# A change to a kernel

A Trainium2 kernel in raw Bass. Each change is traced through the code before it is run; then its result is given, and at the end why.

## The inputs

From the reference program:

~~~python
kernel_name = 'mk_audio_tower_d1_tok_audfeat768_r4_c40f69'
~~~

The reference program's inputs, by name, type and shape:

~~~text
x: float32 [64, 256, 192]
L0_tok_Wq: float32 [8, 16]
L0_tok_bq: float32 [8]
L0_tok_Wkv: float32 [16, 16]
L0_tok_bkv: float32 [8]
L0_attn_Wq: float32 [192, 768]
L0_attn_Wk: float32 [192, 192]
L0_attn_Wv: float32 [192, 192]
L0_attn_Wo: float32 [768, 192]
L0_ffn_in_weight: float32 [768, 192]
L0_ffn_in_bias: float32 [768]
L0_ffn_out_weight: float32 [768, 192]
~~~

## The kernel

This version passes the check below. Parts that the changes do not touch are left out, as marked.

~~~python
from contextlib import ExitStack
import numpy as np
import concourse.bass as bass
from concourse import mybir
ALU = mybir.AluOpType
ACT = mybir.ActivationFunctionType
F32 = mybir.dt.float32
F32R = mybir.dt.float32r
BF16 = mybir.dt.bfloat16
AX_X = mybir.AxisListType.X
P = 128
D = 192
D2 = D - P
DP = 2 * P
T = 16
T2 = T // 2
# ... lines 17 to 24 stand in the diff
TOK_SCALE = float(np.float32(1.0) / np.sqrt(np.float32(D)))
# ... lines 26 to 39 stand in the diff
    cos, sin = np.cos(fr).astype(np.float32), np.sin(fr).astype(np.float32)
# ... lines 41 to 57 stand in the diff
        def sb(name, shape, dt=F32):
            return ctx.enter_context(nc.sbuf_tensor(name, shape, dt))
        def sem(name):
            return ctx.enter_context(nc.semaphore(name))
        RING = [ctx.enter_context(nc.psum_tensor(f"ring{a}", [P, 1536], F32)) for a in range(2)]
        B6 = ctx.enter_context(nc.psum_tensor("bank6", [P, 512], F32))
# ... lines 64 to 82 stand in the diff
        b_hid, wout_sb = sb("b_hid", [P, NM]), sb("wout_sb", [P, NM, D])
        x_sb = sb("x_sb", [P, 2, 2, D])
        x2_sb = sb("x2_sb", [P, 2, 2 * D2])
        qkT1, qT2, kT2 = sb("qkT1", [P, 2, DP]), sb("qT2", [P, 2, P]), sb("kT2", [P, P])
# ... lines 87 to 102 stand in the diff
        HH, HL = sb("HH", [P, 2, 2, P], F32R), sb("HL", [P, 2, 2, P], F32R)
        G, out_sb = sb("G", [P, NM, 2 * P]), sb("out_sb", [P, 2, D])
        s_const, s_w1, s_w2, s_w3 = sem("s_const"), sem("s_w1"), sem("s_w2"), sem("s_w3")
        s_scaled, s_bd, s_hi, s_lo, s_zero, s_warm = (
            sem(n) for n in ("s_scaled", "s_bd", "s_hi", "s_lo", "s_zero", "s_warm"))
        s_warm_exp, s_padded = sem("s_warm_exp"), sem("s_padded")
        pool_passed, dve_passed = sem("pool_passed"), sem("dve_passed")
        x_loaded = sem("x_loaded")
        qkT_mm, s_mm, aT_mm, h_mm = (sem(n) for n in ("qkT_mm", "s_mm", "aT_mm", "h_mm"))
        vq_mm = sem("vq_mm")
        tqk_out, s_masked, s_max = (sem(n) for n in ("tqk_out", "s_masked", "s_max"))
        t_exp, t_rcp, t_norm = sem("t_exp"), sem("t_rcp"), sem("t_norm")
# ... lines 115 to 126 stand in the diff
        spilled, filled = [sem("spilled_01"), sem("spilled_2")], [sem("filled_01"), sem("filled_2")]
        pv_mm, OT_out = sem("pv_mm"), sem("OT_out")
        y_mm, h2_out, h2_copied = sem("y_mm"), sem("h2_out"), sem("h2_copied")
        ln2_st, ln2_mv, ln2_ve, ln2_rs, hn_out = (
            sem(n) for n in ("ln2_st", "ln2_mv", "ln2_ve", "ln2_rs", "hn_out"))
        hT_mm, HH_out, HL_out = sem("hT_mm"), sem("HH_out"), sem("HL_out")
        hid_mm = sem("hid_mm")
        gelu_out = sem("gelu_out")
        ffn_mm, res_out, stored = sem("ffn_mm"), sem("res_out"), sem("stored")
# ... lines 136 to 138 left out
        def need(eng, s, value):
            if not isinstance(value, int) or value > 0:
                eng.wait_ge(s, value)
        def wait_apart(eng, passed, *waits):
            for s, v in waits:
                need(eng, s, v)
            eng.sem_inc(passed, 1)
# ... lines 146 to 155 left out
        def _(sp):
# ... lines 157 to 159 left out
            def load(n):
                for a in range(2):
                    rows = x_dram[bass.ds(2 * n + a, 1)].rearrange("o r i d -> (o r) i d")
                    sp.dma_start(x_sb[:, :, a, :], rows).then_inc(x_loaded, 16)
                    sp.dma_start(x2_sb[:, :, a * D2:(a + 1) * D2], rows[:, :, P:D]).then_inc(x_loaded, 16)
            def blocks_moved(a, q):
                for k, (s0, heads) in enumerate(PIECES):
                    c = slice(s0 * P, (s0 + heads) * P)
# ... lines 168 to 173 stand in the diff
                        sp.dma_start(ET[j * B32:(j + 1) * B32, a, c].rearrange("r (i e) -> r i e", i=NB),
# ... lines 175 to 184 left out
            def step(p, att, ffn, fin, more):
# ... lines 186 to 189 left out
                if att:
                    blocks_moved(0, p)
# ... lines 192 to 198 stand in the diff
            step(0, True, False, False, True)
# ... lines 200 to 208 left out
        def _(act):
# ... lines 210 to 212 left out
            for dst, src in ((win_raw[:, 0:HID], w_in1), (win_raw[:, HID:2 * HID], w_in2), (b_hid[:], b_in),
                             (wo_sb[:], wo.rearrange("(m r) d -> r m d", r=P)),
                             (wout_sb[:], w_out.rearrange("(m r) d -> r m d", r=P))):
                act.dma_start(dst, src).then_inc(s_w3, 16)
            act.wait_ge(s_w2, 16 * 2)
            nc.scalar.copy(WH1[:], w_raw1[:]).then_inc(s_hi, 1)
# ... lines 219 to 229 stand in the diff
                    for s in range(REP * g, REP * (g + 1)):
                        last = nc.scalar.activation(E[:, a, s * P:(s + 1) * P], RING[a][:, s * P:(s + 1) * P], ACT.Exp,
                                                    bias=m_neg[:, a, s:s + 1], accum_out=e_sum[:, a, s:s + 1])
                    last.then_inc(exp_out, 1)
                def heads_out(a, q):
                    for b, c in enumerate((slice(0, 512), slice(512, DQ))):
                        heads = (c.stop - c.start) // P
                        act.wait_ge(pv_mm, 4 * q + 2 * a + b + 1)
                        nc.scalar.copy(OT[:, a, c].rearrange("p (h i c) -> p h i c", h=heads, i=NB),
                                       RING[a][:, c].rearrange("p (i h c) -> p h i c", h=heads, i=NB)).then_inc(OT_out, 1)
                def tok_vq(i):
                    act.wait_ge(vq_mm, 2 * n + i + 1)
                    for k, (dst, bias) in enumerate(((t_v, bias_rows[:, 1:2]), (t_q, bias_sc[:]))):
                        r0 = (i ^ k) * (P // 2)
                        rows = slice(r0, r0 + P // 2)
                        nc.scalar.activation(dst[rows], TOK_VQ[i][rows].rearrange("p (a d) -> p a d", a=2),
                                             ACT.Identity, bias=bias[rows]).then_inc(vq_out, 1)
# ... lines 247 to 266 stand in the diff
                                             accum_out=t_sum[:, a:a + 1]).then_inc(t_exp, 1)
                    act.wait_ge(t_rcp, n + 1)
# ... lines 269 to 287 stand in the diff
                        nc.scalar.copy(F2S[:], win_raw[:, HID:2 * HID]).then_inc(s_hi, 1)
# ... lines 289 to 295 stand in the diff
            run(act, step)
        @block.gpsimd
        def _(pool):
# ... lines 299 to 301 left out
            def step(p, att, tok, ffn, fin):
                n = p + 1
                def rstd2(done, a):
                    wait_apart(pool, pool_passed, (ln2_mv, done))
                    nc.gpsimd.tensor_scalar(ve2[:, a:a + 1], mv2[:, a, 1:2], EPS, None, ALU.add).then_inc(ln2_ve, 1)
# ... lines 307 to 318 stand in the diff
                    pool.wait_ge(rcp_out, 6 * q + 3 * a + k + 1)
# ... lines 320 to 346 stand in the diff
            run(pool, step)
        @block.vector
        def _(dve):
# ... lines 350 to 367 left out
            def ffn_lo():
                dve.wait_ge(s_hi, 4)
                nc.vector.tensor_tensor(FL1[:], win_raw[:, 0:HID], FH1[:].bitcast(F32), ALU.subtract).then_inc(s_lo, 1)
                nc.vector.tensor_tensor(F2S[D2:P, :], win_raw[D2:P, HID:2 * HID], F2S[D2:P, :].bitcast(F32),
                                        ALU.subtract).then_inc(s_lo, 1)
            def stats(src, st, mv, a, s_st, s_mv, done):
                nc.vector.bn_stats(st[:, a, :], src[:, a, :]).then_inc(s_st, 1)
                wait_apart(dve, dve_passed, (s_st, done))
                nc.vector.bn_aggr(mv[:, a, :], st[:, a, :]).then_inc(s_mv, 1)
            def normalise(src, mean_var, rs, dst, a):
                nc.vector.tensor_scalar(dst[:, a, 0:D], src[:, a, :], mean_var[:, a, 0:1], rs[:, a:a + 1],
                                        ALU.subtract, ALU.mult)
                return nc.vector.tensor_scalar(dst[:, a, D:DP], src[:, a, P:D], mean_var[:, a, 0:1], rs[:, a:a + 1],
# ... lines 381 to 414 stand in the diff
                        dve.wait_ge(sc_mm, 6 * p + 3 * a + k + 1)
                        nc.vector.tensor_reduce(
                            m_neg[:, a, REP * g:REP * (g + 1)],
                            RING[a][:, 512 * g:512 * (g + 1)].rearrange("p (h k) -> p h k", k=P),
                            AX_X, ALU.max, negate=True).then_inc(max_out, 1)
# ... lines 420 to 429 left out
                def sums_inverted(a, k, q):
                    g = GROUPS[k]
                    dve.wait_ge(exp_out, 6 * q + 3 * a + k + 1)
                    own = slice(REP * g, REP * (g + 1))
# ... lines 434 to 440 stand in the diff
                def ffn_result():
                    dve.wait_ge(ffn_mm, 2 * (p - 1))
                    need(dve, stored, 32 * (p - 2))
                    dve.wait_ge(h2_copied, p - 1)
# ... lines 445 to 457 stand in the diff
                        dve.wait_ge(s_bd, 5)
                    nc.vector.tensor_tensor(qkT1[:], TOK_QK.rearrange("p (a c) -> p a c", a=2),
                                            bqk_row[:].rearrange("p (o c) -> p o c", o=1).broadcast_to([P, 2, DP]), ALU.add)
                    for a in range(2):
                        own = slice(a * D2, (a + 1) * D2)
# ... lines 463 to 470 stand in the diff
                    dve.wait_ge(s_mm, n + 1)
                    nc.vector.tensor_tensor(t_s[:], TOK_S.rearrange("p (a c) -> p a c", a=2),
                                            smask[:].rearrange("p (o c) -> p o c", o=1).broadcast_to([P, 2, P]),
                                            ALU.add).then_inc(s_masked, 1)
                    dve.wait_ge(s_masked, n + 1)
                    nc.vector.tensor_reduce(t_neg[:], t_s[:], AX_X, ALU.max, negate=True).then_inc(s_max, 1)
# ... lines 477 to 531 stand in the diff
                    need(dve, xT_mm, n)
                    for a in range(2):
                        normalise(h_next, mv1, rs1, xn, a).then_inc(xn_out, 1)
                if att:
                    sums_inverted(1, 1, p)
                    blocks_turned(1, 0, p)
                    sums_inverted(1, 2, p)
# ... lines 539 to 550 stand in the diff
            run(dve, step)
        @block.tensor
        def _(pe):
            def group(out_ap, terms):
                for i, (lhsT, rhs) in enumerate(terms):
                    last = nc.tensor.matmul(out_ap, lhsT, rhs, start=(i == 0), stop=(i == len(terms) - 1))
                return last
# ... lines 558 to 608 stand in the diff
                                                ((2, last_4[:, :, 0:2]), (2, last_4[:, :, 2:4])))):
                        pe.wait_ge(filled[b], 64 * (2 * q + a + 1))
# ... lines 611 to 626 stand in the diff
                            c = slice(m * P, (m + 1) * P)
# ... lines 628 to 650 left out
                def tok_vq():
                    need(pe, h2_out, 2 * p - 1)
                    for i, bank in enumerate(TOK_VQ):
                        nc.tensor.matmul(bank, bd_vqv[:, i:i + 2].rearrange("p b c -> p (b c)"),
                                         x_sb[:, i].rearrange("p a d -> p (a d)"), start=True, stop=True).then_inc(vq_mm, 1)
                def tok_scores():
                    if isinstance(p, int) and p == -1:
                        pe.wait_ge(s_padded, 2)
                    pe.wait_ge(tqk_out, n + 1)
                    pe.wait_ge(vq_out, 4 * n + 4)
                    for a in range(2):
                        last = group(TOK_S[:, a * P:(a + 1) * P], (
# ... lines 663 to 670 stand in the diff
                    for a in range(2):
                        last = nc.tensor.transpose(TOK_AT[:, a * P:(a + 1) * P], t_a[:, a, :], ident[:])
                    last.then_inc(aT_mm, 1)
                def tok_h():
                    pe.wait_ge(aT_out, n + 1)
                    for a in range(2):
                        last = nc.tensor.matmul(TOK_H[:, a * D:(a + 1) * D], t_aT[:, a, :], t_v[:, a, :],
                                                start=True, stop=True)
                    last.then_inc(h_mm, 1)
# ... lines 680 to 692 stand in the diff
                        for a in range(2):
                            last = nc.tensor.transpose(B7[:, (2 * c + a) * P:(2 * c + a + 1) * P],
                                                       hn[:, a, c * P:(c + 1) * P], ident[:])
                    last.then_inc(hT_mm, 1)
                def output(a, q):
# ... lines 698 to 708 left out
                    last.then_inc(y_mm, 1)
                if first == "tok":
                    pe.wait_ge(s_bd, 5)
                if first == "att":
                    pe.wait_ge(s_lo, 2)
# ... lines 714 to 752 stand in the diff
                    probs_v(0, p)
                if tok:
                    x_turned()
                if att:
                    output(0, p)
# ... lines 758 to 764 stand in the diff
        "w_tok": np.tile(np.concatenate([tok_Wq.T, tok_Wkv.T], axis=1), (P // T, 1)),
        "b_tok": np.tile(np.stack([tok_bq, tok_bkv], axis=1), (P // T2, 1)),
        "bq_row": np.tile(tok_bq[None, :], (P, P // T2)),
# ... lines 768 to 791 left out
~~~

## The check

Each version is built for the chip and then run in the instruction-level simulator with its race detector on. The run must end, and the outputs must be finite and agree with the reference within bounds. A version can fail by a data race, a semaphore race, a deadlock, NaN or inf, wrong values, a read of memory that it has not written, or a refusal by the build. The simulator fills memory that was never written with NaN and refuses most reads of bytes that still belong to an earlier tile.

## Change 1, to the kernel above

~~~diff
--- before.py
+++ after.py
@@ -17,8 +17,10 @@
 NH, NKV, HD = 12, 3, 64
 REP = NH // NKV
 DQ, DKV = NH * HD, NKV * HD
-BANKW = 384
-HALF = HD // 2
+NW = DQ + 2 * P + DKV
+V_COLS = slice(NW - DP, NW)
+V_OF = DP - DKV
+PROJ = (3, 0, 1, 2)
 HID = 768
 NM = HID // P
 SCALE = float(np.float32((HD * 4 / 12) ** -0.5))
@@ -26,14 +28,15 @@
 EPS = 1e-5
 HEADS = (0, 4, 1, 5, 2, 6, 3, 7, 8, 10, 9, 11)
 SLOT = {h: h if h < 8 else (8, 9, 10, 11)[h - 8] for h in range(NH)}
-SCORE_ORDER = (8, 4, 9, 5, 0, 6, 1, 7, 2, 10, 3, 11)
+SCORE_ORDER = (0, 4, 1, 5, 8, 6, 9, 7, 2, 10, 3, 11)
 BANK_ENDS = (7, 3, 11)
 GROUPS = (1, 0, 2)
-GELUS = (1, 0, 2)
 B32 = 32
 NB = P // B32
 PIECES = ((0, 8), (8, 4))
 NEG = -1e30
+HEAD_ROWS = [16 * r + i + 32 * u for r in range(2) for u in range(2) for i in range(16)]
+SWAP = [(i + 16) % 32 for i in range(32)]
 def const_tables():
     inv = (1.0 / np.power(np.float32(10000.0), np.arange(0, HD, 2, dtype=np.float32) / np.float32(HD))).astype(np.float32)
     fr = np.outer(np.arange(P, dtype=np.float32), inv).astype(np.float32)
@@ -41,17 +44,18 @@
     row = np.arange(P)
     token = (row + P // 2) % P
     blk = (token[:, None] // T2 == row[None, :] // T2)
+    def lanes(low, high, factor):
+        rows = (np.concatenate([low, high], 1)[token] * np.float32(factor)).astype(np.float32).T[HEAD_ROWS]
+        return np.concatenate([rows, rows], 0)
     return {
         "ident": np.eye(P, dtype=np.float32),
-        "rope_c": np.concatenate([cos, cos], 1)[token],
-        "rope_s": np.concatenate([sin, -sin], 1)[token],
-        "rope_qc": (np.concatenate([cos, cos], 1)[token] * np.float32(SCALE)).astype(np.float32),
-        "rope_qs": (np.concatenate([sin, -sin], 1)[token] * np.float32(SCALE)).astype(np.float32),
+        "rope_kc": lanes(cos, cos, 1.0), "rope_ks": lanes(sin, -sin, 1.0),
+        "rope_qc": lanes(cos, cos, SCALE), "rope_qs": lanes(sin, -sin, SCALE),
         "score_mask": np.where(blk, 0.0, NEG).astype(np.float32),
         "block_ones": (row[:, None] // T == np.arange(P // 2)[None, :] // T2).astype(np.float32),
     }
 def program(nc, x, w_tok, b_tok, bq_row, w_att1, w_att2, wo, w_in1, w_in2, b_in, w_out,
-            c_ident, c_rope_c, c_rope_s, c_rope_qc, c_rope_qs, c_mask, c_blk, out):
+            c_ident, c_rope_kc, c_rope_ks, c_rope_qc, c_rope_qs, c_mask, c_blk, out):
     NSEQ = x.shape[0]
     NP = NSEQ // 2
     with ExitStack() as ctx:
@@ -64,19 +68,20 @@
         B7 = ctx.enter_context(nc.psum_tensor("bank7", [P, 512], F32))
         TOK_QK, TOK_REST = RING[1][:, 0:512], RING[1][:, 512:512 + DP]
         TOK_VQ = (B7[:, 0:2 * D], RING[1][:, 1024:1024 + 2 * D])
-        TOK_S, TOK_AT, TOK_H = B7[:, 0:DP], RING[0][:, 1024:1024 + DP], RING[0][:, 1024:1024 + 2 * D]
-        HIDDEN = (B6[:], RING[0][:, 1024:1536], RING[1][:, 512:1024])
+        TOK_S, TOK_AT, TOK_H = RING[1][:, 512 + DP:1024], B7[:, 0:DP], B7[:, 0:2 * D]
+        HIDDEN = (RING[0][:, 1024:1536], B6[:], RING[1][:, 512:1024])
         ATT_Y = RING[1][:, 1024:1024 + D]
-        ident, rope_c, rope_s = sb("ident", [P, P]), sb("rope_c", [P, HD]), sb("rope_s", [P, HD])
-        rope_qc, rope_qs = sb("rope_qc", [P, HD]), sb("rope_qs", [P, HD])
+        V_MM = RING[0][:, 1024:1536].rearrange("p (a c) -> p a c", a=2)
+        ident = sb("ident", [P, P])
+        rope_kc, rope_ks, rope_qc, rope_qs = (sb(n, [P, P]) for n in ("rope_kc", "rope_ks", "rope_qc", "rope_qs"))
         smask, blk = sb("smask", [P, P]), sb("blk", [P, P // 2])
         half_neg, warm = sb("half_neg", [P, 2]), sb("warm", [P, 2])
         wrep = sb("wrep", [P, 3, T2])
         bd_qk, bd_vqv = sb("bd_qk", [P, P]), sb("bd_vqv", [P, 3, P // 2])
         bqk_row, bias_rows = sb("bqk_row", [P, DP]), sb("bias_rows", [P, 2])
         bias_sc = sb("bias_sc", [P, 1])
-        w_raw1, w_raw2 = sb("w_raw1", [P, 1152]), sb("w_raw2", [P, 1152])
-        WH1, WL1, W2S = (sb(n, [P, 1152], F32R) for n in ("WH1", "WL1", "W2S"))
+        w_raw1, w_raw2 = sb("w_raw1", [P, NW]), sb("w_raw2", [P, NW])
+        WH1, WL1, W2S = (sb(n, [P, NW], F32R) for n in ("WH1", "WL1", "W2S"))
         wo_sb = sb("wo_sb", [P, NM, D])
         win_raw = sb("win_raw", [P, 2 * HID])
         FH1, FL1, F2S = (sb(n, [P, HID], F32R) for n in ("FH1", "FL1", "F2S"))
@@ -87,16 +92,15 @@
         t_q = sb("t_q", [P, 2, D])
         t_s, t_e, t_a, t_aT = (sb(n, [P, 2, P]) for n in ("t_s", "t_e", "t_a", "t_aT"))
         t_neg, t_sum, t_rs = (sb(n, [P, 2]) for n in ("t_neg", "t_sum", "t_rs"))
-        t_v, h_next, h_cur = (sb(n, [P, 2, D]) for n in ("t_v", "h_next", "h_cur"))
+        t_v, h_next = sb("t_v", [P, 2, D]), sb("h_next", [P, 2, D])
+        h_cur, h_wait = [sb("h_cur0", [P, D]), sb("h_cur1", [P, D])], sb("h_wait", [P, D])
         st1, mv1, ve1, rs1 = sb("st1", [P, 2, 6]), sb("mv1", [P, 2, 2]), sb("ve1", [P, 2]), sb("rs1", [P, 2])
         xn = sb("xn", [P, 2, DP])
-        XH, XL = sb("XH", [P, 2, DP], F32R), sb("XL", [P, 2, DP], F32R)
-        rot_c, rot_s = sb("rot_c", [P, 2, DQ + DKV]), sb("rot_s", [P, 2, DQ + DKV])
-        q_tok, k_tok = sb("q_tok", [P, 2, DQ]), sb("k_tok", [P, 2, DP])
-        qkT = sb("qkT", [P, 2, DQ + DP])
+        XH, XL = sb("XH", [P, 2, 2, P], F32R), sb("XL", [P, 2, 2, P], F32R)
+        rot_c, rot_s, qkT = (sb(n, [P, 4, 2, 2, P]) for n in ("rot_c", "rot_s", "qkT"))
         m_neg, e_sum, e_rcp = (sb(n, [P, 2, NH]) for n in ("m_neg", "e_sum", "e_rcp"))
         E, EB, ET = (sb(n, [P, 2, NH * P]) for n in ("E", "EB", "ET"))
-        v_tok, OT = sb("v_tok", [P, 2, DKV]), sb("OT", [P, 2, DQ])
+        v_tok, v_late, OT = sb("v_tok", [P, 2, DKV]), sb("v_late", [P, DKV]), sb("OT", [P, 2, DQ])
         h2, h2_kept = sb("h2", [P, 2, D]), sb("h2_kept", [P, 2, D])
         st2, mv2, ve2, rs2 = sb("st2", [P, 2, 6]), sb("mv2", [P, 2, 2]), sb("ve2", [P, 2]), sb("rs2", [P, 2])
         hn = sb("hn", [P, 2, DP])
@@ -115,12 +119,12 @@
         aT_out, vq_out, h_out = sem("aT_out"), sem("vq_out"), sem("h_out")
         ln1_st, ln1_mv, ln1_ve, ln1_rs, xn_out = (
             sem(n) for n in ("ln1_st", "ln1_mv", "ln1_ve", "ln1_rs", "xn_out"))
-        h_kept = sem("h_kept")
+        h_kept = [sem("h_kept0"), sem("h_kept1")]
+        h_moved = sem("h_moved")
         xT_mm, XH_out, XL_out = sem("xT_mm"), sem("XH_out"), sem("XL_out")
-        qkv_mm = sem("qkv_mm")
-        rot_out = sem("rot_out")
-        v_out, q_out, k_out = sem("v_out"), sem("q_out"), sem("k_out")
-        qT_mm, qT_out = sem("qT_mm"), sem("qT_out")
+        qk_mm, v_mm = sem("qk_mm"), sem("v_mm")
+        rot_out, sin_out, q_out = sem("rot_out"), sem("sin_out"), sem("q_out")
+        v_out, v_kept = sem("v_out"), sem("v_kept")
         sc_mm, low_mm, max_out, exp_out = sem("sc_mm"), sem("low_mm"), sem("max_out"), sem("exp_out")
         rcp_out, prob_out = sem("rcp_out"), sem("prob_out")
         blocks_out = sem("blocks_out")
@@ -168,6 +172,8 @@
                     sp.wait_ge(blocks_out, 6 * q + 3 * a + 2 + k)
                     need(sp, filled[k], 64 * (2 * (q - 1) + a + 1))
                     sp.dma_start(spill[a, :, c], EB[:, a, c]).then_inc(spilled[k], 16)
+                for k, (s0, heads) in enumerate(PIECES):
+                    c = slice(s0 * P, (s0 + heads) * P)
                     need(sp, pv_mm, 4 * (q - 1) + 2 * a + k + 1)
                     sp.wait_ge(spilled[k], 16 * (2 * q + a + 1))
                     for j in range(NB):
@@ -192,7 +198,7 @@
                 if fin:
                     store(p - 2)
             load(0)
-            for dst, src in ((smask, c_mask), (ident, c_ident), (rope_c, c_rope_c), (rope_s, c_rope_s),
+            for dst, src in ((smask, c_mask), (ident, c_ident), (rope_kc, c_rope_kc), (rope_ks, c_rope_ks),
                              (rope_qc, c_rope_qc), (rope_qs, c_rope_qs)):
                 sp.dma_start(dst[:], src).then_inc(s_const, 16)
             step(-1, False, False, False, True)
@@ -219,11 +225,6 @@
             nc.scalar.copy(W2S[:], w_raw2[:]).then_inc(s_hi, 1)
             def step(p, att, tok, ffn, fin):
                 n = p + 1
-                def qk_turned(a):
-                    for b in range(2):
-                        c = slice(512 * b, 512 * (b + 1))
-                        act.wait_ge(qT_mm, 4 * p + 2 * a + b + 1)
-                        nc.scalar.copy(qkT[:, a, c], RING[a][:, c]).then_inc(qT_out, 1)
                 def score_exp(a, k):
                     g = GROUPS[k]
                     act.wait_ge(max_out, 6 * p + 3 * a + k + 1)
@@ -247,20 +248,11 @@
                 if att:
                     act.wait_ge(s_warm_exp, p + 1)
                     nc.scalar.activation(warm[:, 1:2], half_neg[:, 0:1], ACT.Exp).then_inc(s_warm_exp, 1)
-                    qk_turned(0)
                 if tok:
                     if isinstance(p, int) and p == -1:
                         act.wait_ge(s_scaled, 4)
                     tok_vq(0)
                     tok_vq(1)
-                if att:
-                    score_exp(0, 0)
-                if ffn:
-                    heads_out(1, p - 1)
-                if att:
-                    score_exp(0, 1)
-                    score_exp(0, 2)
-                if tok:
                     act.wait_ge(s_max, n + 1)
                     for a in range(2):
                         nc.scalar.activation(t_e[:, a, :], t_s[:, a, :], ACT.Exp, bias=t_neg[:, a:a + 1],
@@ -269,19 +261,26 @@
                     for a in range(2):
                         nc.scalar.activation(t_a[:, a, :], t_e[:, a, :], ACT.Copy,
                                              scale=t_rs[:, a:a + 1]).then_inc(t_norm, 1)
+                if att:
+                    score_exp(0, 0)
+                if tok:
                     act.wait_ge(aT_mm, n + 1)
                     nc.scalar.copy(t_aT[:].rearrange("p a c -> p (a c)"), TOK_AT).then_inc(aT_out, 1)
                 if ffn:
+                    heads_out(1, p - 1)
+                if att:
+                    score_exp(0, 1)
+                    score_exp(0, 2)
+                if ffn:
                     act.wait_ge(hT_mm, p)
                     nc.scalar.copy(HH[:].rearrange("p c a t -> p (c a t)"), B7[:]).then_inc(HH_out, 1)
                 if att:
-                    qk_turned(1)
-                    for g in range(NKV):
-                        score_exp(1, g)
+                    for k in range(NKV):
+                        score_exp(1, k)
                     heads_out(0, p)
                 if tok:
                     act.wait_ge(xT_mm, n + 1)
-                    nc.scalar.copy(XH[:].rearrange("p a c -> p (a c)"), B7[:]).then_inc(XH_out, 1)
+                    nc.scalar.copy(XH[:].rearrange("p c a t -> p (c a t)"), B7[:]).then_inc(XH_out, 1)
                     if isinstance(p, int) and p == -1:
                         act.wait_ge(s_w3, 16 * 5)
                         nc.scalar.copy(FH1[:], win_raw[:, 0:HID]).then_inc(s_hi, 1)
@@ -289,7 +288,7 @@
                 if ffn:
                     act.wait_ge(s_warm, p)
                     nc.scalar.activation(warm[:, 0:1], warm[:, 0:1], ACT.Gelu).then_inc(s_warm, 1)
-                    for m in (2 * j + i for j in GELUS for i in range(2)):
+                    for m in range(NM):
                         act.wait_ge(hid_mm, 3 * (p - 1) + m // 2 + 1)
                         nc.scalar.activation(G[:, m, :], HIDDEN[m // 2][:, (m % 2) * DP:(m % 2 + 1) * DP], ACT.Gelu,
                                              bias=b_hid[:, m:m + 1]).then_inc(gelu_out, 1)
@@ -307,12 +306,14 @@
                     pool.wait_ge(ln2_ve, done)
                     nc.gpsimd.tensor_tensor(rs2[:, a:a + 1], ve2[:, a:a + 1], half_neg[:, 0:1],
                                             ALU.pow).then_inc(ln2_rs, 1)
-                def turned_in(a):
-                    need(pool, qT_mm, 4 * (p - 1) + 2 * a + 2)
-                    for b in range(2):
-                        pool.wait_ge(rot_out, 6 * p + 3 * a + b + 1)
-                        c = slice(b * BANKW, (b + 1) * BANKW)
-                        nc.gpsimd.tensor_tensor(q_tok[:, a, c], rot_c[:, a, c], rot_s[:, a, c],
+                def rotated(a):
+                    need(pool, sc_mm, 6 * (p - 1) + 3 * a + 3)
+                    for i, b in enumerate(PROJ):
+                        pool.wait_ge(rot_out, 4 * p + i + 1)
+                        sin = (rope_ks if b == 3 else rope_qs)[:].rearrange("p (o t) -> p o t", o=1).broadcast_to([P, 2, P])
+                        nc.gpsimd.tensor_tensor(rot_s[:, b, :, a], rot_s[:, b, :, a], sin, ALU.mult).then_inc(sin_out, 1)
+                        pool.wait_ge(sin_out, 8 * p + 4 * a + i + 1)
+                        nc.gpsimd.tensor_tensor(qkT[:, b, :, a], rot_c[:, b, :, a], rot_s[:, b, :, a],
                                                 ALU.add).then_inc(q_out, 1)
                 def probs(a, k, q):
                     g = GROUPS[k]
@@ -320,27 +321,33 @@
                     e = E[:, a, 512 * g:512 * (g + 1)].rearrange("p (h k) -> p h k", h=REP)
                     r = e_rcp[:, a, REP * g:REP * (g + 1)].rearrange("p (h o) -> p h o", o=1).broadcast_to([P, REP, P])
                     nc.gpsimd.tensor_tensor(e, e, r, ALU.mult).then_inc(prob_out, 1)
-                if att:
-                    turned_in(0)
                 if ffn:
                     rstd2(2 * p - 1, 0)
                 if att:
-                    for g in range(NKV):
-                        probs(0, g, p)
-                if ffn:
-                    rstd2(2 * p, 1)
-                if att:
-                    turned_in(1)
-                    wait_apart(pool, pool_passed, (h2_out, 2 * p))
-                    nc.gpsimd.tensor_copy(h_cur[:], h_next[:]).then_inc(h_kept, 1)
-                if ffn:
-                    wait_apart(pool, pool_passed, (h2_out, 2 * p), (res_out, p - 1))
-                    nc.gpsimd.tensor_copy(h2_kept[:], h2[:]).then_inc(h2_copied, 1)
+                    wait_apart(pool, pool_passed, (h2_out, 2 * p - 1), (h_out, p + 1))
+                    nc.gpsimd.tensor_copy(h_cur[0][:], h_next[:, 0, :]).then_inc(h_kept[0], 1)
+                    nc.gpsimd.tensor_copy(h_wait[:], h_next[:, 1, :]).then_inc(h_moved, 1)
+                    rotated(0)
+                    rotated(1)
+                    wait_apart(pool, pool_passed, (v_out, p + 1), (pv_mm, 4 * p))
+                    nc.gpsimd.tensor_copy(v_late[:], v_tok[:, 1]).then_inc(v_kept, 1)
+                    probs(0, 0, p)
+                    probs(0, 1, p)
                 if tok:
                     wait_apart(pool, pool_passed, (ln1_mv, 2 * n + 2))
                     nc.gpsimd.tensor_scalar(ve1[:], mv1[:, :, 1], EPS, None, ALU.add).then_inc(ln1_ve, 1)
                     pool.wait_ge(ln1_ve, n + 1)
                     nc.gpsimd.tensor_tensor(rs1[:], ve1[:], half_neg[:], ALU.pow).then_inc(ln1_rs, 1)
+                if att:
+                    probs(0, 2, p)
+                if ffn:
+                    rstd2(2 * p, 1)
+                if att:
+                    wait_apart(pool, pool_passed, (h2_out, 2 * p), (h_moved, p + 1))
+                    nc.gpsimd.tensor_copy(h_cur[1][:], h_wait[:]).then_inc(h_kept[1], 1)
+                if ffn:
+                    wait_apart(pool, pool_passed, (h2_out, 2 * p), (res_out, p - 1))
+                    nc.gpsimd.tensor_copy(h2_kept[:], h2[:]).then_inc(h2_copied, 1)
                 if att:
                     for k in range(NKV):
                         probs(1, k, p)
@@ -381,34 +388,21 @@
                                                ALU.subtract, ALU.mult)
             def step(p, att, tok, ffn, fin):
                 n = p + 1
-                def rotate(a, banks):
-                    if banks[0] == 0:
-                        need(dve, q_out, 4 * (p - 1) + 2 * a + 2)
-                    for b in banks:
-                        heads = 6 if b < 2 else NKV
-                        src = RING[a][:, 512 * b:512 * b + heads * HD]
-                        c = slice(b * BANKW, b * BANKW + heads * HD)
-                        dve.wait_ge(qkv_mm, 6 * p + 3 * a + b + 1)
-                        cos_t, sin_t = (rope_qc, rope_qs) if b < 2 else (rope_c, rope_s)
-                        cos = cos_t[:].rearrange("p (o d) -> p o d", o=1).broadcast_to([P, heads, HD])
-                        sin = sin_t[:].rearrange("p (o t d) -> p o t d", o=1, t=2).broadcast_to([P, heads, 2, HALF])
-                        nc.vector.tensor_tensor(rot_c[:, a, c].rearrange("p (h d) -> p h d", d=HD),
-                                                src.rearrange("p (h d) -> p h d", d=HD), cos, ALU.mult)
-                        nc.vector.tensor_tensor(rot_s[:, a, c].rearrange("p (h t d) -> p h t d", t=2, d=HALF),
-                                                src.rearrange("p (h t d) -> p h t d", t=2, d=HALF)[:, :, ::-1, :],
-                                                sin, ALU.mult).then_inc(rot_out, 1)
-                def keys_added(a):
-                    need(dve, qT_mm, 4 * (p - 1) + 2 * a + 2)
-                    dve.wait_ge(rot_out, 6 * p + 3 * a + 3)
-                    c = slice(DQ, DQ + 2 * HD)
-                    nc.vector.tensor_tensor(k_tok[:, a, 0:2 * HD], rot_c[:, a, c], rot_s[:, a, c], ALU.add)
-                    c = slice(DQ + 2 * HD, DQ + DKV)
-                    kc, ks = (r[:, a, c].rearrange("p (o d) -> p o d", o=1).broadcast_to([P, 2, HD]) for r in (rot_c, rot_s))
-                    nc.vector.tensor_tensor(k_tok[:, a, 2 * HD:].rearrange("p (o d) -> p o d", o=2),
-                                            kc, ks, ALU.add).then_inc(k_out, 1)
-                def v_out_of_psum(a):
-                    need(dve, pv_mm, 4 * (p - 1) + 2 * a + 2)
-                    nc.vector.tensor_copy(v_tok[:, a], RING[a][:, 1024 + DKV:1024 + 2 * DKV]).then_inc(v_out, 1)
+                def rotate(i):
+                    b = PROJ[i]
+                    if i == 0:
+                        need(dve, q_out, 8 * p)
+                    dve.wait_ge(qk_mm, 4 * p + i + 1)
+                    src = RING[0][:, 512 * (i % 2):512 * (i % 2 + 1)]
+                    cos = (rope_kc if b == 3 else rope_qc)[:].rearrange("p (o t) -> p o t", o=1).broadcast_to([P, 4, P])
+                    nc.vector.tensor_tensor(rot_c[:, b].rearrange("p c a t -> p (c a) t"),
+                                            src.rearrange("p (x t) -> p x t", t=P), cos, ALU.mult)
+                    nc.vector.stream_shuffle(rot_s[:, b].rearrange("p c a t -> p (c a t)"), src, SWAP).then_inc(rot_out, 1)
+                def v_out_of_psum():
+                    need(dve, v_kept, p)
+                    need(dve, pv_mm, 4 * (p - 1) + 2)
+                    dve.wait_ge(v_mm, p + 1)
+                    nc.vector.tensor_copy(v_tok[:], V_MM[:, :, V_OF:DP]).then_inc(v_out, 1)
                 def key_max(a, which):
                     for k in which:
                         g = GROUPS[k]
@@ -434,7 +428,7 @@
                     nc.vector.reciprocal(e_rcp[:, a, own], e_sum[:, a, own]).then_inc(rcp_out, 1)
                 def attention_added(a, done):
                     dve.wait_ge(y_mm, done)
-                    nc.vector.tensor_tensor(h2[:, a, :], ATT_Y, h_cur[:, a, :], ALU.add).then_inc(h2_out, 1)
+                    nc.vector.tensor_tensor(h2[:, a, :], ATT_Y, h_cur[a][:], ALU.add).then_inc(h2_out, 1)
                 def attention_stats(a, done):
                     dve.wait_ge(h2_out, done)
                     stats(h2, st2, mv2, a, ln2_st, ln2_mv, done)
@@ -445,13 +439,9 @@
                     nc.vector.tensor_tensor(out_sb[:], B6[:, 0:2 * D].rearrange("p (a d) -> p a d", a=2), h2_kept[:],
                                             ALU.add).then_inc(res_out, 1)
                 if att:
-                    rotate(0, (0, 1, 2))
-                    keys_added(0)
-                    v_out_of_psum(0)
-                if ffn:
-                    dve.wait_ge(ln2_rs, 2 * p - 1)
-                    need(dve, hT_mm, p - 1)
-                    normalise(h2, mv2, rs2, hn, 0).then_inc(hn_out, 1)
+                    rotate(0)
+                    rotate(1)
+                    rotate(2)
                 if tok:
                     dve.wait_ge(qkT_mm, n + 1)
                     if isinstance(p, int) and p == -1:
@@ -463,8 +453,12 @@
                         nc.vector.tensor_tensor(qT2[own, a, :], TOK_REST[own, 0:P], bqk_row[own, 0:P], ALU.add)
                     nc.vector.tensor_copy(kT2[:], TOK_REST[:, P:DP]).then_inc(tqk_out, 1)
                 if att:
-                    key_max(0, (0, 1, 2))
-                    sums_inverted(0, 0, p)
+                    rotate(3)
+                    v_out_of_psum()
+                if ffn:
+                    dve.wait_ge(ln2_rs, 2 * p - 1)
+                    need(dve, hT_mm, p - 1)
+                    normalise(h2, mv2, rs2, hn, 0).then_inc(hn_out, 1)
                 if tok:
                     if isinstance(p, int) and p == -1:
                         dve.wait_ge(s_const, 16 * 6)
@@ -477,55 +471,55 @@
                     if isinstance(p, int) and p == -1:
                         attention_lo()
                 if att:
-                    blocks_turned(0, 0, p)
-                    sums_inverted(0, 1, p)
-                if ffn:
-                    attention_added(1, 2 * p)
-                if att:
-                    sums_inverted(0, 2, p)
-                if ffn:
-                    attention_stats(1, 2 * p)
-                if att:
-                    blocks_turned(0, 1, p)
+                    key_max(0, (0,))
                 if tok:
                     dve.wait_ge(t_exp, 2 * n + 2)
                     nc.vector.reciprocal(t_rs[:], t_sum[:]).then_inc(t_rcp, 1)
                 if att:
-                    rotate(1, (0,))
+                    key_max(0, (1, 2))
+                    sums_inverted(0, 0, p)
+                    blocks_turned(0, 0, p)
+                if isinstance(p, int) and p == 0:
+                    ffn_lo()
+                if tok:
+                    dve.wait_ge(h_mm, n + 1)
+                    need(dve, h_moved, n)
+                    nc.vector.tensor_tensor(h_next[:], TOK_H.rearrange("p (a d) -> p a d", a=2), t_q[:],
+                                            ALU.add).then_inc(h_out, 1)
+                if att:
+                    sums_inverted(0, 1, p)
+                if tok:
+                    dve.wait_ge(h_out, n + 1)
+                    for a in range(2):
+                        nc.vector.bn_stats(st1[:, a, :], h_next[:, a, :]).then_inc(ln1_st, 1)
+                    wait_apart(dve, dve_passed, (ln1_st, 2 * n + 2))
+                    for a in range(2):
+                        nc.vector.bn_aggr(mv1[:, a, :], st1[:, a, :]).then_inc(ln1_mv, 1)
+                if ffn:
+                    dve.wait_ge(h_kept[1], p)
+                    attention_added(1, 2 * p)
+                if att:
+                    sums_inverted(0, 2, p)
+                if ffn:
+                    attention_stats(1, 2 * p)
+                if att:
+                    blocks_turned(0, 1, p)
+                    key_max(1, (0,))
                     blocks_turned(0, 2, p)
-                    rotate(1, (1, 2))
-                    keys_added(1)
                 if ffn:
                     dve.wait_ge(ln2_rs, 2 * p)
                     normalise(h2, mv2, rs2, hn, 1).then_inc(hn_out, 1)
                 if att:
-                    v_out_of_psum(1)
-                if fin:
-                    ffn_result()
-                if isinstance(p, int) and p == 0:
-                    ffn_lo()
-                if tok:
-                    dve.wait_ge(h_mm, n + 1)
-                    need(dve, h_kept, n)
-                    nc.vector.tensor_tensor(h_next[:], TOK_H.rearrange("p (a d) -> p a d", a=2), t_q[:],
-                                            ALU.add).then_inc(h_out, 1)
+                    key_max(1, (1,))
                 if ffn:
                     dve.wait_ge(HH_out, p)
                     nc.vector.tensor_tensor(HL[:].rearrange("p c a t -> p (c a t)"), B7[:],
                                             HH[:].rearrange("p c a t -> p (c a t)").bitcast(F32),
                                             ALU.subtract).then_inc(HL_out, 1)
-                if att:
-                    key_max(1, (0,))
-                if tok:
-                    dve.wait_ge(h_out, n + 1)
-                    for a in range(2):
-                        nc.vector.bn_stats(st1[:, a, :], h_next[:, a, :]).then_inc(ln1_st, 1)
-                    wait_apart(dve, dve_passed, (ln1_st, 2 * n + 2))
-                    for a in range(2):
-                        nc.vector.bn_aggr(mv1[:, a, :], st1[:, a, :]).then_inc(ln1_mv, 1)
-                if att:
-                    key_max(1, (1, 2))
-                if att:
+                if fin:
+                    ffn_result()
+                if att:
+                    key_max(1, (2,))
                     sums_inverted(1, 0, p)
                 if tok:
                     dve.wait_ge(ln1_rs, n + 1)
@@ -539,12 +533,12 @@
                     blocks_turned(1, 1, p)
                 if tok:
                     dve.wait_ge(XH_out, n + 1)
-                    nc.vector.tensor_tensor(XL[:].rearrange("p a c -> p (a c)"), B7[:],
-                                            XH[:].rearrange("p a c -> p (a c)").bitcast(F32),
+                    nc.vector.tensor_tensor(XL[:].rearrange("p c a t -> p (c a t)"), B7[:],
+                                            XH[:].rearrange("p c a t -> p (c a t)").bitcast(F32),
                                             ALU.subtract).then_inc(XL_out, 1)
                 if att:
                     blocks_turned(1, 2, p)
-                    dve.wait_ge(h_kept, p + 1)
+                    dve.wait_ge(h_kept[0], p + 1)
                     need(dve, h2_copied, p)
                     attention_added(0, 2 * p + 1)
                     attention_stats(0, 2 * p + 1)
@@ -558,51 +552,63 @@
             def step(p, att, tok, ffn, fin):
                 n = p + 1
                 first = {-1: "tok", 0: "att", 1: "ffn"}.get(p) if isinstance(p, int) else None
-                def qkv(a, banks=range(3)):
-                    x1h, x2h, x1l, x2l = XH[:, a, 0:P], XH[:, a, P:DP], XL[:, a, 0:P], XL[:, a, P:DP]
-                    for b in banks:
-                        c = slice(b * BANKW, (b + 1) * BANKW)
-                        if b == 2 and a == 0 and fin:
-                            pe.wait_ge(gelu_out, 6 * (p - 2) + 2)
-                        if b == 2 and a == 1:
-                            need(pe, h2_out, 2 * p)
-                        group(RING[a][:, 512 * b:512 * b + BANKW],
-                              ((x1h, WH1[:, c]), (x1h, WL1[:, c]), (x1l, WH1[:, c]),
-                               (x2h, W2S[:, c]), (x2l, W2S[:, c]))).then_inc(qkv_mm, 1)
-                def qk_turned(a):
-                    for t in range(8):
-                        if t in (0, 3):
-                            pe.wait_ge(q_out, 4 * p + 2 * a + t // 3 + 1)
-                        if t == 6:
-                            pe.wait_ge(k_out, 2 * p + a + 1)
-                        src = q_tok[:, a, t * P:(t + 1) * P] if t < 6 else k_tok[:, a, (t - 6) * P:(t - 5) * P]
-                        last = nc.tensor.transpose(RING[a][:, t * P:(t + 1) * P], src, ident[:])
-                        if t % 4 == 3:
-                            last.then_inc(qT_mm, 1)
-                def ffn_second(a, q):
-                    for m in range(NM):
+                def qk_projected(i):
+                    b = PROJ[i]
+                    if i == 0:
+                        pe.wait_ge(XH_out, p + 1)
+                    else:
+                        need(pe, rot_out, 4 * p + i - 1 if i > 1 else 0)
+                    xh, xl = ([t[:, c].rearrange("p a t -> p (a t)") for c in range(2)] for t in (XH, XL))
+                    for half in range(2):
+                        c = slice((2 * b + half) * P, (2 * b + half + 1) * P)
+                        for k, (w, r) in enumerate(((WH1, xh[0]), (WL1, xh[0]), (W2S, xh[1]), (WH1, xl[0]), (W2S, xl[1]))):
+                            if i == 0 and half == 0 and k == 3:
+                                pe.wait_ge(XL_out, p + 1)
+                            last = nc.tensor.matmul(RING[0][:, 512 * (i % 2) + half * DP:512 * (i % 2) + (half + 1) * DP],
+                                                    w[:, c], r, start=(k == 0), stop=(k == 4))
+                    last.then_inc(qk_mm, 1)
+                def v_projected():
+                    if fin:
+                        pe.wait_ge(gelu_out, 6 * (p - 2) + 2)
+                    for a in range(2):
+                        last = group(V_MM[:, a], [(t[:, k, a], w[:, V_COLS]) for t, k, w in
+                                                  ((XH, 0, WH1), (XH, 0, WL1), (XH, 1, W2S), (XL, 0, WH1), (XL, 1, W2S))])
+                    last.then_inc(v_mm, 1)
+                def ffn_second(a, q, ms=range(NM)):
+                    for m in ms:
                         if m == 0:
                             pe.wait_ge(gelu_out, 6 * q + 6)
                         last = nc.tensor.matmul(B6[:, a * D:(a + 1) * D], G[:, m, a * P:(a + 1) * P], wout_sb[:, m, :],
                                                 start=(m == 0), stop=(m == NM - 1))
-                    last.then_inc(ffn_mm, 1)
+                    if NM - 1 in ms:
+                        last.then_inc(ffn_mm, 1)
                 def scores(a):
-                    pe.wait_ge(qT_out, 4 * p + 2 * a + 2)
-                    pe.wait_ge(v_out, 2 * p + a + 1)
+                    pe.wait_ge(q_out, 8 * p + 4 * a + 4)
+                    if a == 0:
+                        pe.wait_ge(v_out, p + 1)
+                    elif tok:
+                        pe.wait_ge(s_masked, n + 1)
                     for h in SCORE_ORDER:
+                        if a == 1 and h == 8:
+                            need(pe, h2_out, 2 * p)
                         t, half = divmod(HEADS.index(h), 2)
                         if h == 10:
                             pe.wait_ge(low_mm, 2 * p + a + 1)
-                        rows, s, k0 = slice(half * HD, (half + 1) * HD), SLOT[h], DQ + (P if h >= 8 else 0)
-                        last = nc.tensor.matmul(RING[a][:, s * P:(s + 1) * P], qkT[rows, a, t * P:(t + 1) * P],
-                                                qkT[rows, a, k0:k0 + P], start=True, stop=True)
+                        rows, s = slice(half * HD, (half + 1) * HD), SLOT[h]
+                        last = nc.tensor.matmul(RING[a][:, s * P:(s + 1) * P], qkT[rows, t // 2, t % 2, a],
+                                                qkT[rows, 3, h // 8, a], start=True, stop=True)
                         if h in BANK_ENDS:
                             last.then_inc(sc_mm, 1)
                         if h == 9:
                             last.then_inc(low_mm, 1)
                 def probs_v(a, q):
                     if tok and a == 1:
-                        pe.wait_ge(tqk_out, n + 1)
+                        pe.wait_ge(s_masked, n + 1)
+                    elif fin and a == 1:
+                        pe.wait_ge(gelu_out, 6 * (p - 1))
+                    if a == 1:
+                        pe.wait_ge(v_kept, q + 1)
+                    v = v_tok[:, 0] if a == 0 else v_late[:]
                     first_8 = ET[:, a, 0:8 * P].rearrange("p (i h c) -> p i h c", i=NB, h=8)
                     last_4 = ET[:, a, 8 * P:NH * P].rearrange("p (i h c) -> p i h c", i=NB, h=4)
                     for b, halves in enumerate((((0, first_8[:, :, 0:4]), (1, first_8[:, :, 4:8])),
@@ -611,16 +617,16 @@
                         n_cols = (512, 256)[b]
                         for k, (g, src) in enumerate(halves):
                             last = nc.tensor.matmul(RING[a][k * HD:(k + 1) * HD, 512 * b:512 * b + n_cols],
-                                                    v_tok[:, a, g * HD:(g + 1) * HD], src.rearrange("p i h c -> p i (h c)"),
+                                                    v[:, g * HD:(g + 1) * HD], src.rearrange("p i h c -> p i (h c)"),
                                                     start=True, stop=True)
                         last.then_inc(pv_mm, 1)
                 def ffn_first():
                     pe.wait_ge(HH_out, p)
                     for j, bank in enumerate(HIDDEN):
-                        if j == 0:
+                        if j == 0 and att:
+                            pe.wait_ge(exp_out, 6 * p + 3)
+                        if j == 1:
                             need(pe, res_out, p - 1)
-                        if j == 1 and tok:
-                            pe.wait_ge(h_out, n + 1)
                         if j == 2 and att:
                             pe.wait_ge(exp_out, 6 * p + 3 + GROUPS.index(1) + 1)
                         for m in (2 * j, 2 * j + 1):
@@ -663,8 +669,6 @@
                             (qkT1[:, a, 0:P], qkT1[:, a, P:DP]), (qT2[:, a], kT2[:])))
                     last.then_inc(s_mm, 1)
                 def tok_probs_turned():
-                    if att:
-                        pe.wait_ge(exp_out, 6 * p + 3)
                     if first == "tok":
                         pe.wait_ge(s_const, 16 * 6)
                     pe.wait_ge(t_norm, 2 * n + 2)
@@ -680,13 +684,14 @@
                 def x_turned():
                     for a in range(2):
                         pe.wait_ge(xn_out, 2 * n + a + 1)
-                        nc.tensor.transpose(B7[:, a * DP:a * DP + P], xn[:, a, 0:P], ident[:])
-                        last = nc.tensor.transpose(B7[:, a * DP + P:(a + 1) * DP], xn[:, a, P:DP], ident[:])
+                        for c in range(2):
+                            last = nc.tensor.transpose(B7[:, (2 * c + a) * P:(2 * c + a + 1) * P],
+                                                       xn[:, a, c * P:(c + 1) * P], ident[:])
                     last.then_inc(xT_mm, 1)
                 def hn_turned():
                     pe.wait_ge(hn_out, 2 * p)
                     if tok:
-                        pe.wait_ge(s_masked, n + 1)
+                        pe.wait_ge(h_out, n + 1)
                     else:
                         pe.wait_ge(XL_out, NP)
                     for c in range(2):
@@ -714,39 +719,37 @@
                 if first == "ffn":
                     pe.wait_ge(s_lo, 4)
                 if att:
-                    pe.wait_ge(XH_out, p + 1)
-                    pe.wait_ge(XL_out, p + 1)
-                    qkv(0)
+                    qk_projected(0)
+                    qk_projected(1)
+                    qk_projected(2)
                 if tok:
                     tok_qk()
+                    tok_vq()
+                if att:
+                    qk_projected(3)
+                    v_projected()
+                if tok:
+                    tok_scores()
+                if att:
+                    scores(0)
+                if ffn:
+                    probs_v(1, p - 1)
+                if tok:
+                    tok_probs_turned()
                 if fin:
                     ffn_second(0, p - 2)
-                if att:
-                    qk_turned(0)
-                if tok:
-                    tok_vq()
-                if att:
-                    scores(0)
-                if ffn:
-                    probs_v(1, p - 1)
-                if tok:
-                    tok_scores()
+                if tok:
+                    tok_h()
                 if ffn:
                     output(1, p - 1)
                 if att:
-                    qkv(1)
+                    scores(1)
                 if fin:
-                    ffn_second(1, p - 2)
-                if tok:
-                    tok_probs_turned()
-                if att:
-                    qk_turned(1)
-                if tok:
-                    tok_h()
+                    ffn_second(1, p - 2, range(4))
                 if ffn:
                     hn_turned()
-                if att:
-                    scores(1)
+                if fin:
+                    ffn_second(1, p - 2, range(4, NM))
                 if ffn:
                     ffn_first()
                 if att:
@@ -758,7 +761,9 @@
             run(pe, step)
 def laid_out(x, tok_Wq, tok_bq, tok_Wkv, tok_bkv, Wq, Wk, Wv, Wo, in_weight, in_bias, out_weight):
     order = [h * HD + d for h in HEADS for d in range(HD)]
-    w_att = np.concatenate([Wq[:, order], Wk, Wv], axis=1)
+    turned = [h * HD + d for h in HEADS for d in HEAD_ROWS]
+    keys = [h * HD + d for h in (0, 1, 2, 2) for d in HEAD_ROWS]
+    w_att = np.concatenate([Wq[:, turned], Wk[:, keys], Wv], axis=1)
     w_in = in_weight.T
     return {
         "x": x,
~~~

### Trace

1. Hunks in order.
- Constants: NW, V_COLS, V_OF, PROJ, SCORE_ORDER, HEAD_ROWS, SWAP; GELUS goes.
- Rope tables become [P, P], lane by token.
- PSUM aliases move: TOK_S to RING[1] 768:1024, TOK_AT and TOK_H to B7, HIDDEN[0] to RING[0] bank 2, HIDDEN[1] to B6, V_MM to RING[0] bank 2.
- SBUF: XH/XL reordered, rot_c/rot_s/qkT become [P,4,2,2,P], h_cur split, h_wait and v_late new.
- Semaphores: h_kept pair, h_moved, qk_mm, v_mm, sin_out, v_kept.
- SP issues both spills before the fills. ACT, Pool, DVE and PE are reordered; projections go straight to transposed form; weights are repacked.

2. Layout arithmetic. NW = 768+256+192 = 1216, so V_COLS is 960:1216 and Wv sits at 1024:1216, hence `V_MM[:, :, V_OF:DP]` with V_OF = 64 is exactly Wv. HEAD_ROWS gives d 0-15, 32-47, 16-31, 48-63. SWAP exchanges lanes 16 apart inside 32, pairing d with d+32. The table [sin, -sin] then yields low*cos + high*sin and high*cos - low*sin, as the removed reversed view did.

3. Do heads and keys meet? Head h has `t, half = divmod(HEADS.index(h), 2)`; b = t//2 covers tiles 0..5. Keys packed (0,1,2,2) put kv0/kv1 in half tile 0 and kv2 twice in tile 1; `qkT[rows, 3, h // 8, a]` picks kv0 for h=0, kv1 for h=4, kv2 for h=8 and 10. Values agree.

4. x path. `x_turned` writes B7 at (2c+a)*P and XH is viewed "p c a t", so XH[:, c] is [P, 256]. xn columns 192:256 repeat features 128:192, matching the high/low halves of W2S. The five terms are those of the old group. Each output is 256 fp32 columns, two consecutive complete groups per bank; the second start clears only bits of a finished group.

5. Projection ring, p=0: i=0 bank 0, i=1 bank 1, i=2 waits rot_out 1, i=3 waits rot_out 2. At p=3: 13 and 14. `rot_out` rides on the shuffle, the second and last reader of the bank. Four increments a step match `4 * p + i + 1` on Pool. DVE overwrites rot_c/rot_s only after q_out 8p, and Pool adds 8 a step. Is Pool's in-place sine multiply ordered with its add? `pool.wait_ge(sin_out, 8 * p + 4 * a + i + 1)` settles that. Pool never waits on s_const for rope_ks, but rot_out comes from DVE, which passed `s_const, 16 * 6` in step -1.

6. qkT rewrite: `need(pool, sc_mm, 6 * (p - 1) + 3 * a + 3)` is the whole earlier scores(a). Scores(0) waits q_out 8p+4, which implies rot_out 4p+4, so banks 0 and 1 are read out; bank 2 is covered by v_out p+1.

7. Row tiles. The Trainium skill's PSUM page warns that different row tiles must not write one bank at the same time. Order 0,4,1,5,8,6,9,7,2,10,3,11: bank 0 gets only half 0, bank 1 only half 1, bank 2 gets 8 and 9 on half 0, then 10 and 11 on half 1 after `low_mm`. Heads 7, 3 and 11 are last in banks 1, 0 and 2, matching GROUPS (1,0,2).

8. RING[1]. TOK_S shares bank 1 with TOK_REST; tok_scores waits tqk_out n+1, after both reads. probs_v(1, p-1) overwrites banks 0 and 1: with tok it waits s_masked n+1, without it gelu_out 6(p-1), the last gelu of pair p-2. Scores(1) follows output(1), and at p=0 uses s_masked 2. Bank 2 is first touched at h=8, behind `need(pe, h2_out, 2 * p)`; TOK_VQ[1] was read before vq_out 4n+4. tok_qk's own waits are left out.

9. B7 chain: XL_out p+1 before tok_vq; t_norm follows ACT's tok_vq reads before TOK_AT; aT_out before TOK_H; h_out n+1 before hn_turned; DVE reads B7 for HL before xn, so x_turned is safe. In step NP-1, without tok, XL_out NP covers hn_turned.

10. HIDDEN. j=0 waits exp_out 6p+3, all three a=0 exps. v_projected waits gelu_out 6(p-2)+2: gelus now run m=0..5, so that is exactly m=0,1. j=1 in B6 waits res_out p-1. The split ffn_second keeps one B6 group around B7 transposes; start only at m=0, stop at 5, and ffn_mm only when `NM - 1 in ms`.

11. v and residual. v_late is written after v_out p+1 and pv_mm 4p (probs_v(1, p-1) done); its reader waits v_kept q+1. v_tok is rewritten after v_kept p and pv_mm 4(p-1)+2. h_cur[0] is written after h2_out 2p-1 and read after h_kept[0] p+1. h_wait passes to h_cur[1] after h2_out 2p; the next reader waits `h_kept[1], p`. h_next is rewritten after h_moved n, which rides on the second Pool copy; each Q7 core serves its copies in order, so the first has read too.

12. SP. Spill k=1 needs blocks_out 6q+3a+3 before any fill. Could DVE need the fill first? For a=0, blocks_turned(0,2) precedes probs_v(0,p)'s consumers. For a=1, DVE waits XH_out, needing of the same pair only a=0 fills. Shared filled counts: fill(0,q) needs blocks_out 6q+2, which on DVE lies after attention_added(1, 2q), hence after probs_v(1,q-1) consumed its fill. No count is borrowed.

13. Deadlock walk, p=2. PE does projections 0-2, tok_qk, tok_vq, projection 3, v, tok_scores and scores(0); Pool's rotated(0) depends only on rotates and step 1. DVE's key_max(0,0) precedes t_rcp, and PE's scores(0) needs nothing that ACT does behind its t_rcp wait in this step: the `vq_out` that tok_scores waits for comes before it. ACT's aT_mm needs probs_v(1,1), fed from step 1. Pool's pv_mm 8 is that same matmul. DVE's h_mm needs ffn_second(0), whose gelus ended in step 1. Attention_added(1) frees bank 2 for scores(1). hn_turned needs rstd2(4,1), placed after probs(0,2) and reachable. ffn_result precedes Pool's res_out wait and the a=1 sums. No cycle appears.

14. Space: tables +1024, weights +1280, rotations +1024, h_wait and v_late +1536, q_tok/k_tok -8192 bytes; it shrinks. Pool operands are all SBUF. The shuffle reads 512 fp32 of PSUM and writes SBUF; its 32-entry mask is in range.

15. Nothing found stands open. The riskiest access is scores(1) writing bank 2 of RING[1] while ATT_Y may be unread, closed by `need(pe, h2_out, 2 * p)` at h == 8. The remaining doubt is in left-out waits of tok_qk and blocks_turned, and in the builder's view of stream_shuffle. The forecast is a pass.

Verdict before the run: it passes the check (chance of passing: 84 in 100).

### Result

The version passed the check.

## Why change 1 passed

A near version failed with a data race:

~~~text
PsumBankConflict: PSUM bank conflict (core 0): PE WRITE(ring1) and the earlier Activation READ(ring1) both use PSUM bank 4, partitions 0-31, and nothing orders them: the earlier instruction is Activation instruction #1468 and engine PE is only synchronized with Activation instructions through #1464.
Prior Instruction I-640 : ACT Activation wait:S[hid_mm]>=R[Activation_tmp_635] out=[dt.float32@G_set+1280:[[1536, 128], [1, 256]]] in=[dt.float32@ring1_set+768:[[1536, 128], [1, 256]], dt.float32@b_hid_set+5:[[6, 128], [1, 1]], 1, 0] func=ActivationFunctionType.Gelu  update:S[gelu_out]++1
[cut]
~~~

From that version to this one:

~~~diff
--- before.py
+++ after.py
@@ -605,4 +605,6 @@
                     if tok and a == 1:
                         pe.wait_ge(s_masked, n + 1)
+                    elif fin and a == 1:
+                        pe.wait_ge(gelu_out, 6 * (p - 1))
                     if a == 1:
                         pe.wait_ge(v_kept, q + 1)
~~~

The change moves `ffn_second(0, p - 2)` behind `probs_v(1, p - 1)` on PE. In the starting kernel its `pe.wait_ge(gelu_out, 6 * q + 6)`, with q = p - 2, came first, so every gelu of pair p-2 had finished before `probs_v` wrote ring1. After the move, in a step without `tok`, at most `v_projected`'s `6 * (p - 2) + 2` comes earlier (it runs only with `att`), and it covers only m = 0 and 1.

The near version lacks `elif fin and a == 1:` with `pe.wait_ge(gelu_out, 6 * (p - 1))`. Its message names a Gelu reading `ring1_set+768`, with bias element 5. That is m = 5, the right half of `HIDDEN[2]`, in the second bank of ring1. The unordered PE write is to ring1; likely it is the `512 * b` output of `probs_v` with b = 1, in a step without `tok`.

The added wait is for exactly the sixth gelu of pair p-2. With `tok`, `s_masked` follows `tok_scores`, which waits `vq_out, 4 * n + 4`. ACT makes those increments after the previous step's gelus in its FIFO queue.

The deciding rule comes from the message and the Trainium skill's PSUM page: accesses by two engines to one bank and quadrant need an order, even at different columns.

On a chip. No chip run of this version is shown, and a pass in the simulator leaves that open.

The trace in hindsight. The forecast was right. Step 8 decided it: it names `gelu_out 6(p-1)` as the guard of banks 0 and 1 without `tok`, which is the line the near version lacks. For the `tok` branch it cites `s_masked` without following the chain through `vq_out` to ACT's gelus. Step 15 ranks another access, bank 2 under `h2_out`, as the riskiest. The byte sums recount: 1024 + 1280 + 1024 + 1536 = 4864 against 8192. Step 4 on W2S, step 8 on `tok_qk`, and steps 12 and 13 on `blocks_turned` rest on lines left out. The pass settles those doubts for the simulator only.

To carry over. When a PE block is moved later in a software pipeline, list the waits it carried and check, in each branch including the drain steps without `tok`, that every write it used to precede still has an order after the other engine's last read of that PSUM bank.
